# A change to a kernel

A Trainium2 kernel in raw Bass. Each change is traced through the code before it is run; then its result is given, and at the end why.

## The inputs

From the reference program:

~~~python
kernel_name = 'mk_perceiver_d2_seqx_r2_d228d8'
~~~

The reference program's inputs, by name, type and shape:

~~~text
x: float32 [8, 64, 512]
ctx_2048: float32 [8, 1601, 1024]
mask_BxS2_if0: int32 [8, 1601]
L0_xattn_W_in: float32 [512, 512]
L0_xattn_b_in: float32 [512]
L0_xattn_g_res: float32 [512]
L0_xattn_g_init: float32 [1024]
L0_attn_in_proj_w: float32 [2048, 512]
L0_attn_conv_w: float32 [1024, 1, 4]
L0_attn_conv_b: float32 [1024]
L0_attn_x_proj_w: float32 [64, 1024]
L0_attn_dt_proj_w: float32 [1024, 32]
L0_attn_dt_proj_b: float32 [1024]
L0_attn_A_log: float32 [1024, 16]
L0_attn_D: float32 [1024]
L0_attn_out_proj_w: float32 [512, 1024]
L0_ffn_W1: float32 [2048, 512]
L0_ffn_b1: float32 [2048]
L0_ffn_W2: float32 [512, 2048]
L0_ffn_b2: float32 [512]
L1_xattn_Wq: float32 [512, 1024]
L1_xattn_Wkv: float32 [1024, 2048]
L1_xattn_null_kv: float32 [2, 64]
L1_xattn_Wout: float32 [1024, 512]
L1_xattn_ln_scale: float32 [512]
L1_xattn_ln_bias: float32 [512]
L1_attn_W_qkv: float32 [1536, 512]
L1_attn_b_qkv: float32 [1536]
L1_attn_W_out: float32 [512, 512]
L1_attn_b_out: float32 [512]
L1_attn_quantum_weights: float32 [4, 8, 8]
L1_attn_photonic_phases: float32 [16, 512]
L1_attn_entanglement_gates: float32 [3, 8, 4]
L1_attn_superposition_logits: float32 [4]
L1_ffn_w_router: float32 [8, 512]
L1_ffn_w_gate: float32 [1024, 512]
L1_ffn_w_down: float32 [8, 512, 1024]
~~~

## The kernel

This version passes the check below. Parts that the changes do not touch are left out, as marked.

~~~python
import itertools
import math
from contextlib import ExitStack
import numpy as np
import concourse.bass as bass
from concourse import mybir
f32 = mybir.dt.float32
f16 = mybir.dt.float16
bf16 = mybir.dt.bfloat16
i32 = mybir.dt.int32
ALU = mybir.AluOpType
ACT = mybir.ActivationFunctionType
AX = mybir.AxisListType
P = 128
B, S, D = 8, 64, 512
TOK = B * S
NT = TOK // P
DC = D // P
CTX, CW = 1601, 1024
ROUND = 1.5 * 2.0**23
BANK = 512
class Chain:
    def __init__(self, eng, sem):
        self.eng, self.sem, self.n = eng, sem, 0
# ... lines 25 to 32 left out
class Stage:
    def __init__(self, nc, name):
        self.nc, self.name, self.stack, self.held = nc, name, ExitStack(), []
# ... lines 36 to 43 left out
    def sb(self, name, shape, dt=f32):
        return self.stack.enter_context(self.nc.sbuf_tensor(f"{self.name}_{name}", shape, dt))
    def ps(self, name, banks=1, dt=f32):
        return self.stack.enter_context(self.nc.psum_tensor(f"{self.name}_{name}", [P, banks * BANK], dt))
    def sem(self, name):
        self.held.append(self.nc.alloc_semaphore(name=f"{self.name}_{name}"))
        return self.held[-1]
    def sems(self, names):
        return [self.sem(n) for n in names.split()]
    def block(self):
        return self.stack.enter_context(self.nc.Block())
def norm_transpose(nc, name, x, xn, xt, ident, eps, rms_eps=None, gain=None, transpose=True, load=None, vw=None,
                   units=0):
# ... lines 57 to 151 left out
HEADS, DH = 16, 64
PAIRS = HEADS // 2
GROUPS = 2
GP = PAIRS // GROUPS
CC = CW // P
JT = (CTX + P - 1) // P
KEYS = CTX + 1
LAST = CTX - (JT - 1) * P
W_UP = 64.0
FULL = CTX // P
KQ = 4
KN = 201
KN_LAST = KEYS // 2 - (KQ - 1) * KN
# ... lines 165 to 168 left out
    def __init__(self, region):
        self.region, self.at = region, 0
    def take(self, shape, dt=f32):
# ... lines 172 to 180 left out
class ValueWork:
    RING = 3
    SLOTS = 4
    CTX_SLOTS = 3
    TILES = B * FULL + B // 2 + 1
    QUADS = 17
# ... lines 187 to 189 left out
        self.nc, self.io, self.vd = nc, io, vd
        self.wv = [st.sb(f"wv{i}", [P, CC, PAIRS * P], f16) for i in range(2)]
        self.quads = None
        self.quad_out = [outer.sem(f"quad_out{s}") for s in range(4)]
        self.ctx = [[st.sb(f"ctx{s}{i}", [P, CC, P], f16) for i in range(2)] for s in range(self.CTX_SLOTS)]
        self.ring = [st.sb(f"ring{s}", [P, CW]) for s in range(self.RING)]
        self.vst = [st.sb(f"vst{s}", [P, GP, 2, P], f16) for s in range(self.SLOTS)]
        pv = st.ps("pv", 2)
        self.banks = [pv[:, i * BANK:(i + 1) * BANK] for i in range(2)]
        self.it_hi, self.it_lo, self.prod, self.vhi, self.vlo = st.sems("it_hi it_lo prod vhi vlo")
        self.ld = [st.sem(f"ld{s}") for s in range(self.RING)]
# ... lines 201 to 225 left out
        kind, n = self.items[i]
# ... lines 227 to 233 left out
        kind, n = self.items[i]
        if kind in ("weight", "top", "bottom"):
# ... lines 236 to 261 left out
        kind, n = self.items[i]
# ... lines 263 to 275 left out
        kind, n = self.items[i]
# ... lines 277 to 354 left out
        last = max(u for u in range(self.UNITS) if u % self.SLOTS == s)
        engine.wait_ge(self.v_out[s], self.outs_before(last + self.SLOTS))
class QuadWork:
# ... lines 358 to 360 left out
    OF_SUMS = {2: 0, 1: 1, 4: 2, 5: 3}
    BY_POOL = [1, 2, 4, 5]
    BY_DVE = [0, 3, 6]
    OUTS = [(0, 0), (1, 1), (0, 1), (1, 0)]
    OUT_HELD = [2, 3, 0, 1]
# ... lines 366 to 369 left out
        self.nc, self.vw, self.banks, self.moved, self.keys = nc, vw, banks, moved, keys
# ... lines 371 to 380 left out
        self.raws = [r[:, :] for r in vw.ring] + [raw]
        self.sums = st.sb("sums", [P, self.SUMS, half * P])
        self.held = st.sb("held", [P, 4, BANK])
        own = st.sb("parts", [P, self.OWN, 2, half * P], f16)
        self.slots = [own[:, i, :, :] for i in range(self.OWN)]
# ... lines 386 to 393 left out
        self.ld = [st.sem(f"ld_raw{s}") for s in range(self.RAWS)]
# ... lines 395 to 401 left out
        left, right = slice(0, BANK), slice(BANK, 2 * BANK)
        n = 4 * c
        def low(r, temp):
            dve.wait_ge(self.t_hi, n + r + 1)
            nc.vector.scalar_tensor_tensor(self.t[r][:, 1, c, :], temp, W_UP, self.t[r][:, 0, c, :], ALU.mult,
                                           ALU.subtract).then_inc(self.t_lo, 1)
# ... lines 408 to 427 left out
        vw = self.vw
# ... lines 429 to 446 left out
        vw = self.vw
# ... lines 448 to 462 left out
        vw = self.vw
# ... lines 464 to 498 left out
    def high(self, act, i, r):
        o = 7 * i + r
        x = self.source(act, i, r)
        if o >= len(self.slots):
            act.wait_ge(self.s_prod, o - len(self.slots) + 1)
        elif self.free_at[o]:
            act.wait_ge(self.vw.prod, self.free_at[o])
        self.nc.scalar.activation(self.slot(i, r)[:, 0, :], x, ACT.Copy).then_inc(self.op_hi, 1)
    def low(self, dve, i, r):
        x = self.source(dve, i, r)
        dve.wait_ge(self.op_hi, 7 * i + r + 1)
        s = self.slot(i, r)
        self.nc.vector.tensor_tensor(s[:, 1, :], x, s[:, 0, :], ALU.subtract).then_inc(self.op_lo, 1)
# ... lines 512 to 531 left out
    def out_high(self, act, i, k):
        act.wait_ge(self.added, 7 * i + self.OUT_ADDED[k])
        if i:
            act.wait_ge(self.v_out[k], self.outs_before(i, k))
        else:
            self.vw.all_out(act, k)
        self.nc.scalar.activation(self.vw.vst[k][:, :, 0, :], self.result(k),
                                  ACT.Copy).then_inc(self.out_hi, 1)
    def out_low(self, dve, i, k):
        dve.wait_ge(self.out_hi, 4 * i + k + 1)
        self.nc.vector.tensor_tensor(self.vw.vst[k][:, :, 1, :], self.result(k),
                                     self.vw.vst[k][:, :, 0, :], ALU.subtract).then_inc(self.out_lo, 1)
# ... lines 544 to 550 left out
        nc, vw, half = self.nc, self.vw, CC // 2
        left, right = slice(0, BANK), slice(BANK, 2 * BANK)
# ... lines 553 to 584 left out
    def act(self, act):
        keys = self.keys
        for i in range(self.vw.QUADS):
            nxt = range(7) if i + 1 < self.vw.QUADS else ()
# ... lines 589 to 612 stand in the diff
        for i in range(self.vw.QUADS):
            more = i + 1 < self.vw.QUADS
            s, later = divmod(i, 2)
            step = s < keys.STEPS
# ... lines 617 to 645 stand in the diff
    ORDER = [0, 3, 5, 2, 4, 1, 6]
    WIDE = BANK // 2
    STEPS = CC // 2 * 2
    def __init__(self, nc, io, st, tk, raw, moved):
        self.nc, self.io, self.tk, self.moved = nc, io, tk, moved
        self.raw = raw.rearrange("p (k j n) -> p k j n", k=2, j=2)
        self.ld_keyw, self.made, self.hi, self.lo = st.sems("ld_keyw kw_made kw_hi kw_lo")
        w11, w12, w21, w22 = [self.raw[:, i, j, :] for i in range(2) for j in range(2)]
        self.quarters = w11, w12, w21, w22
        self.source = {0: w11, 3: w21, 5: w22, 2: w11, 4: w12, 1: w11, 6: w11}
    def load(self, sp, s):
# ... lines 657 to 672 left out
    def high(self, act, s, n):
        r = self.ORDER[n]
        act.wait_ge(self.made, 4 * s + n - 2)
        self.nc.scalar.activation(self.place(s, r, 0), self.source[r], ACT.Copy, scale=W_UP).then_inc(self.hi, 1)
    def low(self, dve, s, n):
        r = self.ORDER[n]
        dve.wait_ge(self.hi, 7 * s + n + 1)
        self.nc.vector.scalar_tensor_tensor(self.place(s, r, 1), self.source[r], W_UP, self.place(s, r, 0), ALU.mult,
                                            ALU.subtract).then_inc(self.lo, 1)
    def low_given(self, dve, s):
        w11, w12, w21, w22 = self.quarters
        for n in range(3):
            self.low(dve, s, n)
        dve.wait_ge(self.lo, 7 * s + 3)
        self.nc.vector.tensor_tensor(w11, w12, w11, ALU.subtract).then_inc(self.made, 1)
        dve.wait_ge(self.made, 4 * s + 1)
        self.nc.vector.tensor_tensor(w12, w22, w12, ALU.subtract).then_inc(self.made, 1)
# ... lines 690 to 693 left out
    def fourth(self, dve, s):
        w11, w12, w21, w22 = self.quarters
        dve.wait_ge(self.lo, 7 * s + 6)
        self.nc.vector.tensor_tensor(w11, w21, w11, ALU.subtract).then_inc(self.made, 1)
# ... lines 698 to 701 left out
def depool_stream(nc, io, k, vw, x, xn, xt, region):
# ... lines 703 to 706 left out
    PT = (CTX + P - 1) // P
    with Stage(nc, "dp") as st:
        lens_i = st.sb("lens_i", [P, PT, B], i32)
        carve = Carve(region)
# ... lines 711 to 872 left out
NQ = 8
# ... lines 874 to 877 left out
        carve = Carve(region)
# ... lines 879 to 884 left out
        def load(sp):
            for c in range(DC):
                sp.dma_start(w[:, c, :], io.in_proj[:, c, :]).then_inc(ld_wc[c], 16)
# ... lines 888 to 892 left out
    HALF = TOK // 2
    def __init__(self, io, keep, r1):
        self.io = io
# ... lines 896 to 920 left out
        banks = vw.banks
        vw.banks = banks + [proj[:, i * BANK:(i + 1) * BANK] for i in (2, 3)]
# ... lines 923 to 1055 left out
    vw.banks = banks
def mamba_scan(nc, io, k, vw, xa, delta, a_neg, work, bc):
    HALF, UNITS_PER_STEP, UNITS_BEHIND = bc.HALF, 5, 4
    NB = HALF // S
    STEPS = 2 * EC
# ... lines 1061 to 1069 left out
        banks = vw.banks
        vw.banks = banks + [more[:, i * BANK:(i + 1) * BANK] for i in range(2)]
# ... lines 1072 to 1147 left out
    vw.banks = banks
# ... lines 1149 to 1152 left out
        skipped, gated, out_ready, added = st.sems("skipped gated out_ready added")
# ... lines 1154 to 1192 left out
def bitnet(nc, io, k, vw, x, xn, xt, r1, region):
    with Stage(nc, "bn") as st:
        w = r1
        ld_w = [st.sem(f"ld_w{i}") for i in range(2)]
        def load(sp):
            sp.dma_start(w, io.w1.rearrange("p c n -> p (c n)")).then_inc(ld_w[0], 16)
        norm_transpose(nc, "n2", x, xn, xt, k.ident, 1e-5, transpose=False, load=load, vw=vw, units=2)
        carve = Carve(region)
# ... lines 1201 to 1345 left out
        def _(pe):
# ... lines 1347 to 1399 left out
            first(3)
            vw.pe(pe, 4)
# ... lines 1402 to 1408 stand in the diff
        ld_w = st.sem("ld_w")
        def load(sp):
            sp.dma_start(w, io.w_q).then_inc(ld_w, 16)
        norm_transpose(nc, "n3", x, xn, xt, k.ident, 1e-5, load=load, vw=vw, units=2)
        p_q = st.ps("p_q", 4)
        q_ready, q_high, q_low, moved = st.sems("q_ready q_high q_low moved")
        banks = [p_q[:, i * BANK:(i + 1) * BANK] for i in range(4)]
        keys = KeyWeights(nc, io, st, tk, region[:, 24 * 512:28 * 512].bitcast(f32), moved)
        quads = vw.quads = QuadWork(nc, vw, st, region, banks + vw.banks, moved, keys)
        block = st.block()
        REST = vw.left()
        LAST_UNITS = REST - PAIRS
# ... lines 1421 to 1428 stand in the diff
        def _(g):
            quads.pool(g)
# ... lines 1431 to 1461 left out
        def _(dve):
# ... lines 1463 to 1468 left out
            for g in range(GROUPS):
                nc.vector.tensor_copy(q_parts[:, :, g, 1, :, :],
                                      q[:, 1, g * GP:(g + 1) * GP, :].rearrange("p c (b s) -> p b c s", b=B))\
                    .then_inc(moved, 1)
            vw.dve(dve, LAST_UNITS - 2)
            quads.begin_dve(dve)
# ... lines 1475 to 1487 stand in the diff
    OUT_HELD = [2, 3, 0, 1]
    OUT_ADDED = [6, 9, 12, 14]
    ADDS = [(1, 2, 1), (0, 1, 2), (2, 2, 3), (3, 0, 4), (1, 1, 4), (0, 0, 5), (1, 1, 6)]
    ADD_AT = {(0, 0): 0, (0, 1): 1, (1, 0): 2, (1, 1): 3, (2, 0): 4, (2, 1): 5, (3, 0): 6, (4, 0): 7, (3, 1): 8, (4, 1): 9,
              (5, 0): 10, (5, 1): 11, (6, 0): 12, (6, 1): 13}
# ... lines 1493 to 1511 stand in the diff
        if i >= self.QUADS:
            return
        if i:
# ... lines 1515 to 1548 stand in the diff
        self.low_of_sum(g, i, 2)
# ... lines 1550 to 1560 stand in the diff
        g.wait_ge(self.op_hi, 7 * i + r + 1)
        s = self.slot(i, r)
        g.tensor_tensor(s[:, 1, :], x, s[:, 0, :], ALU.subtract).then_inc(self.s_lo, 1)
    def high(self, act, i, r):
# ... lines 1565 to 1567 left out
        before = 7 * i + r - self.SLOTS
# ... lines 1569 to 1571 left out
    def low(self, dve, i, r):
        if i >= self.QUADS:
            return
        x = self.source(dve, i, r)
        dve.wait_ge(self.op_hi, 7 * i + r + 1)
        s = self.slot(i, r)
        self.nc.vector.tensor_tensor(s[:, 1, :], x, s[:, 0, :], ALU.subtract).then_inc(self.op_lo, 1)
# ... lines 1579 to 1610 left out
    def add(self, dve, i, n, h):
# ... lines 1612 to 1616 left out
        if i and n in self.OVER_OUT:
            dve.wait_ge(self.out_lo, 4 * (i - 1) + self.OVER_OUT[n])
        m = 14 * i + 2 * r + h
        dve.wait_ge(self.prod, m + 1)
        w = self.wide(i)
# ... lines 1622 to 1679 stand in the diff
        banks = p_s[:, :].rearrange("p (a n) -> p a n", n=BANK)
        def scores(h):
            a, w, _ = COLS_OF[h]
# ... lines 1683 to 1745 stand in the diff
                b, p = divmod(f, PAIRS)
                if f:
                    g.wait_ge(q_ready, 2 * f)
                if f >= 2:
                    g.wait_ge(scored, 2 * f - 2)
                for h in range(2):
                    g.tensor_copy(q_diag[f % 2][h * DH:(h + 1) * DH, :, h * S:(h + 1) * S],
                                  q_parts[h * DH:(h + 1) * DH, b, p // GP, :, p % GP, :]).then_inc(q_ready, 1)
# ... lines 1754 to 1766 stand in the diff
                    g.wait_ge(kw.s_lo, min(4 * (i + 1) + 2 * later, 4 * kw.QUADS))
                    diagonal(f + 1)
                    g.wait_ge(q_ready, 2 * f + 4)
                if t < PARTS and not later:
                    kw.sums_first(g, i + 1)
                elif t < PARTS:
                    kw.sums_second(g, i + 1)
        @block.tensor
# ... lines 1775 to 1792 stand in the diff
                G, p = divmod(f, GP)
# ... lines 1794 to 1803 stand in the diff
                    w = tile_rows(j) + (j == JT - 1)
# ... lines 1805 to 1807 left out
                    for i, h in enumerate(heads):
                        last = nc.tensor.matmul(o[i][:, 0:S], v[0:w, j, 1, h], a[0:w, 0, j, h], start=False,
                                                stop=(j == JT - 1))
                        if j == JT - 1:
# ... lines 1812 to 1827 stand in the diff
                act.wait_ge(max_done, f + 1)
                if f:
                    act.wait_ge(wl_done, f)
                for h in range(2):
                    nc.scalar.activation(probs[:, COLS_OF[h][2]].rearrange("p (a n) -> p a n", n=COLS_OF[h][1]), scores(h),
                                         ACT.Exp, bias=nbias, scale=1.0 / (8 * W_UP),
# ... lines 1834 to 1866 stand in the diff
        @block.vector
        def _(dve):
            def peak_of(f):
                for h in range(2):
                    dve.wait_ge(scored, 2 * f + h + 1)
                    nc.vector.tensor_reduce(peak[:, h:h + 1], scores(h), AX.XY, ALU.max).then_inc(peak_done, 1)
                dve.wait_ge(peak_done, 2 * f + 2)
                nc.vector.tensor_scalar(nbias, peak[:, 0:1], peak[:, 1:2], -1.0 / (8 * W_UP),
                                        ALU.max, ALU.mult).then_inc(max_done, 1)
            def inverse(f):
                dve.wait_ge(exp_done, 2 * f + 2)
                nc.vector.tensor_scalar(rsum[:, 0:1], rsum[:, 0:1], rsum[:, 1:2], 1.0 / P_UP, ALU.add,
                                        ALU.mult).then_inc(sum_done, 1)
                dve.wait_ge(sum_done, f + 1)
                nc.vector.reciprocal(rinv, rsum[:, 0:1]).then_inc(inv_done, 1)
            def weights_low(f):
# ... lines 1883 to 1889 stand in the diff
                b, g = divmod(G, GROUPS)
                dve.wait_ge(av_done, 2 * (G + 1) * GP)
                dve.wait_ge(q_ready, 2 * (G + 1) * GP)
                both = p_o[:, :].rearrange("p (c l s) -> p l c s", l=2, s=S)
                o = o_t[:, b, g * GP:(g + 1) * GP, :]
                nc.vector.tensor_scalar(o, both[:, 0, :, :], 1.0 / (W_UP * P_UP), None, ALU.mult).then_inc(o_first, 1)
                dve.wait_ge(o_first, G + 1)
                nc.vector.scalar_tensor_tensor(o, both[:, 1, :, :], 1.0 / (W_UP * P_UP), o, ALU.mult,
                                               ALU.add).then_inc(o_copied, 1)
# ... lines 1899 to 1945 stand in the diff
    with Stage(nc, "co") as st:
        w = st.sb("w", [P, PAIRS, D])
        scale, bias = st.sb("scale", [P, D]), st.sb("bias", [P, D])
# ... lines 1949 to 2065 left out
        spare = n_all[:, :, :].rearrange("p a n -> p (a n)")
        wide = [spare[:, i * BANK:(i + 1) * BANK] for i in range(4)]
# ... lines 2068 to 2087 left out
        var_ready, root_ready, xn_ready, xt_ready, xt_done, ld_w, ld_s, ld_v, ld_o, made, chain, gc = st.sems(
            "var_ready root_ready xn_ready xt_ready xt_done ld_w ld_s ld_v ld_o made chain gc")
        p_ready, raw_done, sq_done, n_ready, root_done, inv_done, r_ready, n_done = st.sems(
            "p_ready raw_done sq_done n_ready root_done inv_done r_ready n_done")
# ... lines 2092 to 2441 left out
            def exps(a):
                act.wait_ge(diffed, a + 1)
                if a:
                    act.wait_ge(wn_done, a)
                for c in range(CIRC):
                    nc.scalar.activation(e[:, c, :], pat[:, a, :], ACT.Exp, scale=kappa[:, c:c + 1]).then_inc(e_done, 1)
# ... lines 2448 to 2565 left out
            def inverse():
                dve.wait_ge(root_done, 1)
                c.link(nc.vector.tensor_scalar(root, root, 1e-12, None, ALU.max))
                nc.vector.reciprocal(inv, root).then_inc(inv_done, 1)
# ... lines 2570 to 2755 left out
NE = 8
CAP = math.ceil(TOK / NE * 1.25)
HW = 2 * D
WC = HW // P
def experts(nc, io, k, x, xn, xt):
    with Stage(nc, "ex") as st:
        RING = 3
# ... lines 2763 to 2769 left out
        def load(sp):
            sp.dma_start(w_r[:, :, :], io.w_r).then_inc(ld_r, 16)
            sp.dma_start(w_g[:, :, :], io.w_g).then_inc(ld_g, 16)
            for e in range(RING):
                load_down(sp, e)
# ... lines 2775 to 2781 left out
        upto, slots = st.sb("upto", [P, P]), st.sb("slots", [P, CAP])
        before = st.sb("before", [P, NE, NE])
        gate, mask, rank, pos, comb = [st.sb(n, [P, NT, NE]) for n in "gate mask rank pos comb".split()]
        more, same = st.sb("more", [P, NT, NE, NE]), st.sb("same", [P, NT, NE, NE])
        one = st.sb("one", [P, 3, NT])
# ... lines 2787 to 2792 left out
        HALF = NE * CAP // 2
# ... lines 2794 to 2946 left out
def build(nc, io):
    with ExitStack() as stack:
        def sb(name, shape, dt=f32):
            return stack.enter_context(nc.sbuf_tensor(name, shape, dt))
        x = sb("x", [P, NT, D])
        work = sb("work", [P, NT * D + DC * TOK])
        xn = work[:, 0:NT * D].rearrange("p (t d) -> p t d", d=D)
        xt = work[:, NT * D:].rearrange("p (c t) -> p c t", t=TOK)
# ... lines 2955 to 2978 left out
        q_parts = work[:, :].bitcast(f16).rearrange("p (b g l c s) -> p b g l c s", b=B, g=GROUPS, l=2, c=GP)
        o_t = work[:, :].rearrange("p (b c s) -> p b c s", b=B, c=PAIRS)
        with Stage(nc, "early") as early:
            r1 = early.sb("r1", [P, DC * HID])[:, :]
# ... lines 2983 to 2995 stand in the diff
        with Stage(nc, "end") as st:
# ... lines 2997 to 3001 left out
def more_data(a, data, rows, columns):
# ... lines 3003 to 3013 left out
    data["null_k"] = np.tile(a["L1_xattn_null_kv"][0], 2)[:, None]
    data["null_v"] = np.tile(a["L1_xattn_null_kv"][1], P // DH)[None]
    keys = np.zeros((B, KQ, 2, KN, CW), np.float32)
# ... lines 3017 to 3023 left out
    whole = np.zeros((B, JT * P, CW), np.float32)
# ... lines 3025 to 3049 left out
def kernel(**inputs):
# ... lines 3051 to 3075 left out
    io = Namespace()
    arrays = {}
    for name, v in data.items():
        v = np.ascontiguousarray(v)
        arrays[f"in_{name}"] = v
# ... lines 3081 to 3087 stand in the diff
    got = run_bass_kernel_spmd(nc, [arrays], core_ids=[0]).results[0]["out"]
    return got.transpose(1, 0, 2).reshape(B, S, D)
~~~

## The check

Each version is built for the chip and then run in the instruction-level simulator with its race detector on. The run must end, and the outputs must be finite and agree with the reference within bounds. A version can fail by a data race, a semaphore race, a deadlock, NaN or inf, wrong values, a read of memory that it has not written, or a refusal by the build. The simulator fills memory that was never written with NaN and refuses most reads of bytes that still belong to an earlier tile.

## Change 1, to the kernel above

~~~diff
--- before.py
+++ after.py
@@ -589,24 +589,24 @@
             s, later = divmod(i, 2)
             step = s < keys.STEPS
             self.keep(act, i)
+            for r in nxt[0:3]:
+                self.high(act, i + 1, r)
+            if step and later:
+                keys.high(act, s, 3)
+                keys.high(act, s, 4)
+            self.out_high(act, i, 0)
+            for r in nxt[3:5]:
+                self.high(act, i + 1, r)
+            self.out_high(act, i, 1)
             if step and not later:
                 keys.high_given(act, s)
             elif step:
-                keys.high(act, s, 3)
-                keys.high(act, s, 4)
-            for r in nxt[0:3]:
-                self.high(act, i + 1, r)
-            self.out_high(act, i, 0)
-            if step and later:
                 keys.high(act, s, 5)
-            for r in nxt[3:5]:
-                self.high(act, i + 1, r)
-            self.out_high(act, i, 1)
-            if step and later:
-                keys.high(act, s, 6)
             for r in nxt[5:7]:
                 self.high(act, i + 1, r)
             self.out_high(act, i, 2)
+            if step and later:
+                keys.high(act, s, 6)
             self.out_high(act, i, 3)
     def dve(self, dve):
         keys = self.keys
@@ -617,29 +617,29 @@
             if more:
                 self.low(dve, i + 1, 0)
             self.add(dve, i, 0)
-            if step and not later:
-                keys.low_given(dve, s)
-            elif step:
+            self.add(dve, i, 1)
+            if step and later:
                 keys.low(dve, s, 3)
                 keys.low(dve, s, 4)
                 keys.second(dve, s)
-            self.add(dve, i, 1)
             self.add(dve, i, 2)
             self.out_low(dve, i, 0)
-            if step and later:
-                keys.low(dve, s, 5)
-                keys.fourth(dve, s)
             if more:
                 self.low(dve, i + 1, 3)
             self.add(dve, i, 3)
             self.add(dve, i, 4)
             self.out_low(dve, i, 1)
-            if step and later:
-                keys.low(dve, s, 6)
+            if step and not later:
+                keys.low_given(dve, s)
+            elif step:
+                keys.low(dve, s, 5)
+                keys.fourth(dve, s)
             if more:
                 self.low(dve, i + 1, 6)
             self.add(dve, i, 5)
             self.out_low(dve, i, 2)
+            if step and later:
+                keys.low(dve, s, 6)
             self.add(dve, i, 6)
             self.out_low(dve, i, 3)
 class KeyWeights:
@@ -1402,7 +1402,7 @@
             for t in range(NT):
                 second(t)
 P_UP = 4096.0
-def queries(nc, io, k, vw, x, xn, xt, q_parts, region, tk):
+def queries(nc, io, k, vw, x, xn, xt, q_parts, region, tk, first_raw, x_saved, ld_first):
     with Stage(nc, "cq") as st:
         carve = Carve(region)
         w, q = carve.take([P, DC, PAIRS * P]), carve.take([P, 2, PAIRS, TOK], f16)
@@ -1421,8 +1421,11 @@
         assert vw.at["pe"] == vw.before_queries, vw.at
         @block.sync
         def _(sp):
+            sp.dma_start(io.x_kept, x[:, :, :]).then_inc(x_saved, 16)
             vw.sp(sp, PAIRS)
             quads.begin_sp(sp)
+            sp.wait_ge(x_saved, 16)
+            sp.dma_start(first_raw, io.ctx_k[0, 0, 0, :, :]).then_inc(ld_first, 16)
             vw.sp(sp, LAST_UNITS)
             quads.sp(sp)
         @block.gpsimd
@@ -1475,13 +1478,12 @@
             vw.dve(dve, 2)
             quads.dve(dve)
 class KeyWork:
-    SLOTS = 9
-    STAGED = 3
+    SLOTS = 8
     BANKS = 3
     QUADS = B * KQ
     HALF = CC // 2
     WIDE = HALF * KN
-    OF_SUMS = {2: 0, 1: 1, 4: 2, 5: 3}
+    OF_SUMS = {2: 0, 4: 1, 1: 2, 5: 3}
     BY_POOL = [1, 2, 4, 5]
     BY_DVE = [0, 3, 6]
     OUTS = [(0, 0), (1, 1), (0, 1), (1, 0)]
@@ -1493,19 +1495,31 @@
     AFTER = [None, 0, 0, 1, 1, 3, 4]
     READ = [None, 0, 1, 2, 4, 5, 6]
     OVER_OUT = {0: 4, 1: 3, 3: 2}
-    def __init__(self, nc, io, st, kd, tk, rest, banks):
-        self.nc, self.io, self.kd, self.tk, self.banks = nc, io, kd, tk, banks
+    def __init__(self, nc, io, st, tk, rest, first_raw, ld_first, scored, banks):
+        self.nc, self.io, self.tk, self.banks, self.scored = nc, io, tk, banks, scored
         carve = Carve(rest)
-        self.raws = [carve.take([P, 2, self.WIDE]) for t in range(2)]
-        self.slots = [carve.take([P, 2, self.WIDE], f16) if s < 6 else st.sb(f"slot{s}", [P, 2, self.WIDE], f16)[:, :, :]
-                      for s in range(self.SLOTS)]
-        self.staged = [st.sb(f"k_out{s}", [P, self.HALF, 2, KN], f16)[:, :, :, :] for s in range(self.STAGED)]
-        self.sums = st.sb("sums", [P, 2, self.WIDE])
+        self.raws = [first_raw.rearrange("p (h n) -> p h n", h=2), carve.take([P, 2, self.WIDE])]
+        self.slots = [carve.take([P, 2, self.WIDE], f16) for s in range(self.SLOTS)]
+        self.spare = carve.take([P, 2, P], f16)
+        self.sum = st.sb("sum", [P, self.WIDE])
         self.held = st.sb("held", [P, 4, self.HALF, KN])
+        store = st.sb("store", [P, 4 * PAIRS * 4 * KN], f16)
+        self.store = store[:, :].rearrange("p (a b c d e t l n) -> p a b c d e t l n", a=2, b=2, c=2, d=2, e=2, t=2, l=2)
         self.s_made, self.op_hi, self.op_lo, self.s_lo, self.prod, self.copied, self.added, self.out_hi, self.out_lo, \
-            self.out_clear = st.sems("s_made op_hi op_lo s_lo prod copied added out_hi out_lo out_clear")
-        self.ld = [st.sem(f"ld_raw{t}") for t in range(2)]
-        self.k_out = [st.sem(f"k_landed{s}") for s in range(self.STAGED)]
+            self.null_in = st.sems("s_made op_hi op_lo s_lo prod copied added out_hi out_lo null_in")
+        self.ld = [ld_first, st.sem("ld_raw1")]
+    def cell(self, b, p, q):
+        if b == 0:
+            return KQ * p + q
+        return self.cell(b - 1, 2 * q + p // GP, p % GP)
+    def keys_of(self, b, p, q):
+        n = self.cell(b, p, q)
+        return self.store[(slice(None),) + tuple(n >> k & 1 for k in (4, 3, 2, 1, 0))]
+    def cells(self, b, g, q):
+        first, by_one, by_two = [self.cell(b, g * GP + j, q) for j in (0, 1, 2)]
+        one, two = (by_one - first).bit_length() - 1, (by_two - first).bit_length() - 1
+        v = self.store[(slice(None),) + tuple(slice(None) if k in (one, two) else first >> k & 1 for k in (4, 3, 2, 1, 0))]
+        return v if two > one else v.rearrange("p a b t l n -> p b a t l n")
     def wide(self, i):
         return KN if i % KQ < KQ - 1 else KN_LAST
     def load(self, sp, i):
@@ -1515,34 +1529,33 @@
             sp.wait_ge(self.op_lo, 3 * i)
             sp.wait_ge(self.s_lo, 4 * i)
         for t in range(2):
-            sp.dma_start(self.raws[t][:, :, :].rearrange("p h n -> p (h n)"),
-                         self.io.ctx_k[i // KQ, i % KQ, t, :, :]).then_inc(self.ld[t], 16)
-    def clear_out(self, g):
-        for o in self.staged:
-            g.memset(o, 0.0).then_inc(self.out_clear, 1)
+            if i or t:
+                sp.dma_start(self.raws[t].rearrange("p h n -> p (h n)"),
+                             self.io.ctx_k[i // KQ, i % KQ, t, :, :]).then_inc(self.ld[t], 16)
     def slot(self, i, r):
         return self.slots[(7 * i + r) % self.SLOTS]
     def source(self, engine, i, r):
         if r in self.OF_SUMS:
             n = self.OF_SUMS[r]
             engine.wait_ge(self.s_made, 4 * i + n + 1)
-            return self.raws[1][:, 0, :] if n == 2 else self.sums[:, n % 3, :]
+            return [self.sum[:, :], self.raws[1][:, 0, :], self.raws[0][:, 0, :], self.raws[0][:, 1, :]][n]
         t, h = {0: (0, 0), 3: (0, 1), 6: (1, 1)}[r]
         engine.wait_ge(self.ld[t], 16 * (i + 1))
         return self.raws[t][:, h, :]
     def sums_first(self, g, i):
         if i >= self.QUADS:
             return
-        s, (a, b) = self.sums, self.raws
+        s, (a, b) = self.sum[:, :], self.raws
         for t in range(2):
             g.wait_ge(self.ld[t], 16 * (i + 1))
         if i:
             g.wait_ge(self.s_lo, 4 * i)
-        g.tensor_tensor(s[:, 0, :], b[:, 0, :], b[:, 1, :], ALU.add).then_inc(self.s_made, 1)
+        g.tensor_tensor(s, b[:, 0, :], b[:, 1, :], ALU.add).then_inc(self.s_made, 1)
         g.wait_ge(self.s_made, 4 * i + 1)
-        g.tensor_tensor(s[:, 1, :], s[:, 0, :], a[:, 0, :], ALU.subtract).then_inc(self.s_made, 1)
+        g.tensor_tensor(b[:, 0, :], a[:, 0, :], b[:, 0, :], ALU.subtract).then_inc(self.s_made, 1)
         g.wait_ge(self.s_made, 4 * i + 2)
-        g.tensor_tensor(b[:, 0, :], a[:, 0, :], b[:, 0, :], ALU.subtract).then_inc(self.s_made, 1)
+        g.wait_ge(self.op_lo, 3 * i + 1)
+        g.tensor_tensor(a[:, 0, :], s, a[:, 0, :], ALU.subtract).then_inc(self.s_made, 1)
         g.wait_ge(self.s_made, 4 * i + 3)
         self.low_of_sum(g, i, 1)
         g.wait_ge(self.s_lo, 4 * i + 1)
@@ -1550,11 +1563,13 @@
     def sums_second(self, g, i):
         if i >= self.QUADS:
             return
+        a = self.raws[0]
         g.wait_ge(self.s_lo, 4 * i + 2)
         self.low_of_sum(g, i, 4)
         g.wait_ge(self.s_lo, 4 * i + 3)
-        g.tensor_tensor(self.sums[:, 0, :], self.raws[0][:, 1, :], self.sums[:, 1, :], ALU.subtract)\
-            .then_inc(self.s_made, 1)
+        g.wait_ge(self.op_lo, 3 * i + 2)
+        g.tensor_tensor(a[:, 1, :], a[:, 1, :], a[:, 0, :], ALU.subtract).then_inc(self.s_made, 1)
+        g.wait_ge(self.s_made, 4 * i + 4)
         self.low_of_sum(g, i, 5)
     def low_of_sum(self, g, i, r):
         x = self.source(g, i, r)
@@ -1622,58 +1637,52 @@
         self.nc.vector.tensor_tensor(self.part(out, h, w), self.bank(m), self.part(other, h, w), ALU.add)\
             .then_inc(self.added, 1)
     def result(self, i, k):
-        return self.held[:, self.OUT_HELD[k], :, 0:self.wide(i)]
+        return self.held[:, self.OUT_HELD[k], :, 0:self.keys_in(i, k)].rearrange("p (a b) n -> p a b n", a=2)
+    def keys_in(self, i, k):
+        return self.wide(i) - (i % KQ == KQ - 1 and self.OUTS[k][0])
     def out_place(self, i, k, l):
-        return self.staged[(4 * i + k) % self.STAGED][:, :, l, 0:self.wide(i)]
+        t, g = self.OUTS[k]
+        return self.cells(i // KQ, g, i % KQ)[:, :, :, t, l, 0:self.keys_in(i, k)]
     def out_high(self, act, i, k):
         act.wait_ge(self.added, 14 * i + self.OUT_ADDED[k])
-        n = 4 * i + k
-        if n >= self.STAGED:
-            act.wait_ge(self.k_out[n % self.STAGED], 16 * (n // self.STAGED))
-        else:
-            act.wait_ge(self.out_clear, self.STAGED)
+        b, q = divmod(i, KQ)
+        if b:
+            act.wait_ge(self.scored, 2 * ((b - 1) * PAIRS + 2 * q + self.OUTS[k][1] + 1))
         self.nc.scalar.activation(self.out_place(i, k, 0), self.result(i, k), ACT.Copy).then_inc(self.out_hi, 1)
     def out_low(self, dve, i, k):
         dve.wait_ge(self.out_hi, 4 * i + k + 1)
         self.nc.vector.tensor_tensor(self.out_place(i, k, 1), self.result(i, k), self.out_place(i, k, 0), ALU.subtract)\
             .then_inc(self.out_lo, 1)
-    def out(self, sp, i, k):
-        sp.wait_ge(self.out_lo, 4 * i + k + 1)
-        t, g = self.OUTS[k]
-        n = 4 * i + k
-        sp.dma_start(self.kd[i // KQ, i % KQ, t, g * GP:(g + 1) * GP, :, :].rearrange("c p n -> p c n"),
-                     self.staged[n % self.STAGED].rearrange("p c l n -> p c (l n)")).then_inc(self.k_out[n % self.STAGED], 16)
-    def landed(self, sp, b):
-        last = 4 * KQ * (b + 1)
-        for s in range(self.STAGED):
-            sp.wait_ge(self.k_out[s], 16 * len(range(s, last, self.STAGED)))
-def attend(nc, io, k, q_parts, o_t, vd, kd, tk, rest, quads):
+    def null_key(self, dve, i, nk):
+        if i % KQ == KQ - 1:
+            for g in range(2):
+                o = self.cells(i // KQ, g, KQ - 1)[:, :, :, 1, :, KN_LAST - 1]
+                self.nc.vector.tensor_copy(o, nk[:, None, None, :].to_broadcast([P, 2, 2, 2])).then_inc(self.null_in, 1)
+def attend(nc, io, k, x, q_parts, o_t, vd, tk, rest, first_raw, ld_first, quads):
     with Stage(nc, "ca") as st:
         p_k = st.ps("p_k", KeyWork.BANKS)
-        kw = KeyWork(nc, io, st, kd, tk, rest, [p_k[:, i * BANK:(i + 1) * BANK] for i in range(KeyWork.BANKS)])
+        scored = st.sem("scored")
+        kw = KeyWork(nc, io, st, tk, rest, first_raw, ld_first, scored, [p_k[:, i * BANK:(i + 1) * BANK] for i in range(KeyWork.BANKS)])
         probs = st.sb("probs", [P, KEYS])
         parts = st.sb("parts", [P, 2, JT * P], f16)
-        vals = [st.sb(f"vals{s}", [P, JT, 2, P], f16) for s in range(2)]
-        turned = [st.sb(f"turned{s}", [P, 2, JT, P], f16) for s in range(2)]
-        keys = [st.sb(f"keys{s}", [P, 2 * KQ, 2, KN], f16) for s in range(2)]
-        q_diag = [st.sb(f"q_diag{s}", [P, 2, P], f16) for s in range(2)]
-        nk, nk_parts = st.sb("nk", [P, 1]), st.sb("nk_parts", [P, 2], f16)
-        nv, nv_parts = st.sb("nv", [1, P]), st.sb("nv_parts", [1, 2, P], f16)
+        vals = st.sb("vals", [P, JT, 2, P], f16)
+        turned = st.sb("turned", [P, 2, JT, P], f16)
+        q_diag = [st.sb("q_diag", [P, 2, P], f16), kw.spare]
+        nk_parts = st.sb("nk_parts", [P, 2], f16)
+        left = x[:, :, :].rearrange("p t d -> p (t d)")[:, CC * KN:]
+        nk, nv, nv_parts = left[:, 0:1], left[0:1, 2:P + 2], left[0:1, P + 2:2 * P + 2].bitcast(f16).rearrange("p (l f) -> p l f", l=2)
         small = st.sb("small", [P, 6])
         peak, nbias, rsum, rinv = small[:, 0:2], small[:, 2:3], small[:, 3:5], small[:, 5:6]
         p_s = st.ps("p_s", KQ)
         p_o = st.ps("p_o")
-        scored, peak_done, max_done, exp_done, sum_done, inv_done, wh_done, wl_done, av_done, o_copied, \
-            q_zero, q_ready, pad_zero, ld_null, null_high, null_low, null_set, key_set, o_first = \
-            st.sems("scored peak_done max_done exp_done sum_done inv_done wh_done wl_done av_done o_copied "
-                    "q_zero q_ready pad_zero ld_null null_high null_low null_set key_set o_first")
-        ld_v = [st.sem(f"ld_v{s}") for s in range(2)]
-        ld_k = [st.sem(f"ld_k{s}") for s in range(2)]
-        t_done = [st.sem(f"t_done{s}") for s in range(2)]
+        peak_done, max_done, exp_done, sum_done, inv_done, wh_done, wl_done, av_done, o_copied, \
+            q_zero, q_ready, pad_zero, ld_null, null_high, null_low, null_set, o_first, x_back, ld_v, t_done = \
+            st.sems("peak_done max_done exp_done sum_done inv_done wh_done wl_done av_done o_copied "
+                    "q_zero q_ready pad_zero ld_null null_high null_low null_set o_first x_back ld_v t_done")
         block = st.block()
         NF = B * PAIRS
         PARTS = 2 * kw.QUADS
-        BEHIND = 2 * KQ + 1
+        BEHIND = 2 * KQ
         STEPS = NF + BEHIND
         COLS_OF = [(slice(0, KQ - 1), 2 * KN, slice(0, (KQ - 1) * 2 * KN)),
                    (slice(KQ - 1, KQ), 2 * KN_LAST, slice((KQ - 1) * 2 * KN, KEYS))]
@@ -1683,63 +1692,44 @@
             return banks[:, a, 0:w]
         @block.sync
         def _(sp):
-            def load_keys(f):
-                b, p = divmod(f, PAIRS)
-                if p == 0:
-                    kw.landed(sp, b)
-                if f >= 2:
-                    sp.wait_ge(scored, 2 * (f - 1))
-                o = keys[f % 2]
-                source = kd[b, :, :, p, :, :].rearrange("q t p n -> p (q t) n")
-                sp.dma_start(o[:, 0:2 * KQ - 1, :, :].rearrange("p a l n -> p a (l n)"), source[:, 0:2 * KQ - 1, :])\
-                    .then_inc(ld_k[f % 2], 16)
-                sp.dma_start(o[:, 2 * KQ - 1, :, 0:KN_LAST - 1],
-                             source[:, 2 * KQ - 1, :].rearrange("p (l n) -> p l n", l=2)[:, :, 0:KN_LAST - 1])\
-                    .then_inc(ld_k[f % 2], 16)
             def load_values(f):
                 b, p = divmod(f, PAIRS)
-                if f >= 2:
-                    sp.wait_ge(av_done, 2 * (f - 1))
-                v = vals[f % 2]
-                sp.dma_start(v[:, 0:FULL, :, :].rearrange("p j l f -> p j (l f)"),
-                             vd[b, p, 0:FULL * P, :, :].rearrange("(j k) l f -> k j (l f)", k=P)).then_inc(ld_v[f % 2], 16)
-                sp.dma_start(v[0:LAST, FULL, :, :].rearrange("p l f -> p (l f)"),
-                             vd[b, p, FULL * P:CTX, :, :].rearrange("k l f -> k (l f)")).then_inc(ld_v[f % 2], 16)
+                if f:
+                    sp.wait_ge(av_done, 2 * f)
+                sp.dma_start(vals[:, 0:FULL, :, :].rearrange("p j l f -> p j (l f)"),
+                             vd[b, p, 0:FULL * P, :, :].rearrange("(j k) l f -> k j (l f)", k=P)).then_inc(ld_v, 16)
+                sp.dma_start(vals[0:LAST, FULL, :, :].rearrange("p l f -> p (l f)"),
+                             vd[b, p, FULL * P:CTX, :, :].rearrange("k l f -> k (l f)")).then_inc(ld_v, 16)
             def turn(f, l):
                 if f == 0:
                     sp.wait_ge(pad_zero, 1)
-                if f >= 2:
-                    sp.wait_ge(av_done, 2 * (f - 1))
+                else:
+                    sp.wait_ge(av_done, 2 * f)
                 sp.wait_ge(wl_done if l else wh_done, f + 1)
-                sp.dma_start(turned[f % 2][:, l, :, :], parts[:, l, :], transpose=True).then_inc(t_done[f % 2], 16)
+                sp.dma_start(turned[:, l, :, :], parts[:, l, :], transpose=True).then_inc(t_done, 16)
             kw.load(sp, 0)
-            sp.dma_start(nk[:, :], io.null_k).then_inc(ld_null, 16)
-            sp.dma_start(nv[:, :], io.null_v).then_inc(ld_null, 16)
+            sp.dma_start(nk, io.null_k).then_inc(ld_null, 16)
+            sp.dma_start(nv, io.null_v).then_inc(ld_null, 16)
             kw.load(sp, 1)
             quads.drain(sp)
             load_values(0)
-            load_values(1)
             sp.wait_ge(null_low, 2)
-            for s in range(2):
-                sp.dma_start(vals[s][LAST:LAST + 1, FULL, :, :], nv_parts[:, :, :]).then_inc(null_set, 16)
+            sp.dma_start(vals[LAST:LAST + 1, FULL, :, :], nv_parts).then_inc(null_set, 16)
             for t in range(STEPS):
                 f, (i, later) = t - BEHIND, divmod(t, 2)
-                if t and not later:
+                if not later:
                     kw.load(sp, i + 1)
-                if 0 <= f + 1 < NF:
-                    load_keys(f + 1)
-                if t < PARTS and later:
-                    kw.out(sp, i, 0)
+                if t == PARTS:
+                    sp.wait_ge(kw.op_lo, 3 * kw.QUADS)
+                    sp.wait_ge(kw.s_lo, 4 * kw.QUADS)
+                    sp.wait_ge(null_set, 16)
+                    sp.dma_start(x[:, :, :], io.x_kept).then_inc(x_back, 16)
+                if f >= 1:
+                    load_values(f)
                 if f >= 0:
                     turn(f, 0)
                     turn(f, 1)
-                if t < PARTS and later:
-                    kw.out(sp, i, 1)
-                    kw.out(sp, i, 2)
-                if 2 <= f + 1 < NF:
-                    load_values(f + 1)
-                if t < PARTS and later:
-                    kw.out(sp, i, 3)
+            sp.wait_ge(x_back, 16)
         @block.gpsimd
         def _(g):
             def diagonal(f):
@@ -1754,13 +1744,11 @@
             kw.sums_first(g, 0)
             kw.sums_second(g, 0)
             g.wait_ge(kw.s_lo, 4)
-            kw.clear_out(g)
             for s in range(2):
                 g.memset(q_diag[s][:, :, :], 0.0).then_inc(q_zero, 1)
             g.memset(parts[:, :, KEYS:], 0.0).then_inc(pad_zero, 1)
             g.wait_ge(q_zero, 2)
             g.wait_ge(pad_zero, 1)
-            g.wait_ge(kw.out_clear, kw.STAGED)
             for t in range(STEPS):
                 f, (i, later) = t - BEHIND, divmod(t, 2)
                 if 0 <= f + 1 < NF:
@@ -1775,18 +1763,19 @@
         def _(pe):
             def score(f):
                 pe.wait_ge(q_ready, 2 * f + 2)
-                pe.wait_ge(ld_k[f % 2], 32 * (f // 2 + 1))
-                if f == 0:
-                    pe.wait_ge(key_set, 2)
-                else:
+                if f:
                     pe.wait_ge(exp_done, 2 * f)
-                q, x = q_diag[f % 2], keys[f % 2]
+                b, p = divmod(f, PAIRS)
+                if p == 0:
+                    pe.wait_ge(kw.out_lo, 4 * KQ * (b + 1))
+                    pe.wait_ge(kw.null_in, 2 * (b + 1))
+                q = q_diag[f % 2]
                 for n in range(KQ):
-                    w = KN if n < KQ - 1 else KN_LAST
+                    w, x = KN if n < KQ - 1 else KN_LAST, kw.keys_of(b, p, n)
                     o = p_s[:, n * BANK:n * BANK + 2 * w].rearrange("p (a n) -> p a n", n=w)
-                    nc.tensor.matmul(o, q[:, 0, :], x[:, 2 * n:2 * n + 2, 0, 0:w], start=True, stop=False)
-                    nc.tensor.matmul(o, q[:, 0, :], x[:, 2 * n:2 * n + 2, 1, 0:w], start=False, stop=False)
-                    last = nc.tensor.matmul(o, q[:, 1, :], x[:, 2 * n:2 * n + 2, 0, 0:w], start=False, stop=True)
+                    nc.tensor.matmul(o, q[:, 0, :], x[:, :, 0, 0:w], start=True, stop=False)
+                    nc.tensor.matmul(o, q[:, 0, :], x[:, :, 1, 0:w], start=False, stop=False)
+                    last = nc.tensor.matmul(o, q[:, 1, :], x[:, :, 0, 0:w], start=False, stop=True)
                     if n >= KQ - 2:
                         last.then_inc(scored, 1)
             def attend_to(f):
@@ -1794,10 +1783,10 @@
                 if G and p == 0:
                     pe.wait_ge(o_copied, G)
                 if f == 0:
-                    pe.wait_ge(null_set, 32)
-                pe.wait_ge(ld_v[f % 2], 32 * (f // 2 + 1))
-                pe.wait_ge(t_done[f % 2], 32 * (f // 2 + 1))
-                v, a = vals[f % 2], turned[f % 2]
+                    pe.wait_ge(null_set, 16)
+                pe.wait_ge(ld_v, 32 * (f + 1))
+                pe.wait_ge(t_done, 32 * (f + 1))
+                v, a = vals, turned
                 heads = [slice(h * DH, (h + 1) * DH) for h in range(2)]
                 o = [p_o[h, 2 * p * S:2 * (p + 1) * S] for h in heads]
                 for j in range(JT):
@@ -1812,16 +1801,19 @@
                             last.then_inc(av_done, 1)
             for t in range(STEPS + 1):
                 f = t - BEHIND
+                if t < PARTS:
+                    for n in range(3):
+                        kw.pe(pe, 7 * t + n)
                 if 0 <= f < NF:
                     score(f)
                 if t < PARTS:
-                    for n in range(3):
-                        kw.pe(pe, 7 * t + n)
+                    kw.pe(pe, 7 * t + 3)
+                    kw.pe(pe, 7 * t + 4)
                 if f >= 1:
                     attend_to(f - 1)
                 if t < PARTS:
-                    for n in range(3, 7):
-                        kw.pe(pe, 7 * t + n)
+                    kw.pe(pe, 7 * t + 5)
+                    kw.pe(pe, 7 * t + 6)
         @block.scalar
         def _(act):
             def exps(f):
@@ -1834,33 +1826,35 @@
                                          accum_out=rsum[:, h:h + 1]).then_inc(exp_done, 1)
             def weights_high(f):
                 if f:
-                    act.wait_ge(t_done[(f - 1) % 2], 32 * ((f - 1) // 2 + 1))
+                    act.wait_ge(t_done, 32 * f)
                 act.wait_ge(exp_done, 2 * f + 2)
                 act.wait_ge(inv_done, f + 1)
                 nc.scalar.activation(parts[:, 0, 0:KEYS], probs[:, :], ACT.Copy, scale=rinv).then_inc(wh_done, 1)
             for r in range(7):
                 kw.high(act, 0, r)
             act.wait_ge(ld_null, 32)
-            nc.scalar.activation(nk_parts[:, 0:1], nk[:, :], ACT.Copy, scale=W_UP).then_inc(null_high, 1)
-            nc.scalar.activation(nv_parts[:, 0, :], nv[:, :], ACT.Copy, scale=W_UP).then_inc(null_high, 1)
+            nc.scalar.activation(nk_parts[:, 0:1], nk, ACT.Copy, scale=W_UP).then_inc(null_high, 1)
+            nc.scalar.activation(nv_parts[:, 0, :], nv, ACT.Copy, scale=W_UP).then_inc(null_high, 1)
             for t in range(STEPS):
                 f, (i, later) = t - BEHIND, divmod(t, 2)
                 if t < PARTS and not later:
                     kw.keep(act, i, 0)
                     kw.keep(act, i, 1)
-                if f >= 0:
-                    exps(f)
-                    weights_high(f)
-                if t < PARTS and not later:
                     kw.high(act, i + 1, 0)
-                    kw.high(act, i + 1, 1)
-                    kw.high(act, i + 1, 2)
                 elif t < PARTS:
                     kw.out_high(act, i, 0)
                     kw.high(act, i + 1, 3)
                     kw.high(act, i + 1, 4)
                     kw.out_high(act, i, 1)
-                    kw.high(act, i + 1, 5)
+                if f >= 0:
+                    exps(f)
+                if t < PARTS:
+                    kw.high(act, i + 1, 5 if later else 1)
+                if f >= 0:
+                    weights_high(f)
+                if t < PARTS and not later:
+                    kw.high(act, i + 1, 2)
+                elif t < PARTS:
                     kw.out_high(act, i, 2)
                     kw.high(act, i + 1, 6)
                     kw.out_high(act, i, 3)
@@ -1883,7 +1877,7 @@
                 dve.wait_ge(inv_done, f + 1)
                 dve.wait_ge(wh_done, f + 1)
                 if f:
-                    dve.wait_ge(t_done[(f - 1) % 2], 32 * ((f - 1) // 2 + 1))
+                    dve.wait_ge(t_done, 32 * f)
                 nc.vector.scalar_tensor_tensor(parts[:, 1, 0:KEYS], probs[:, :], rinv, parts[:, 0, 0:KEYS],
                                                ALU.mult, ALU.subtract).then_inc(wl_done, 1)
             def leave(G):
@@ -1899,47 +1893,50 @@
             for r in kw.BY_DVE:
                 kw.low(dve, 0, r)
             dve.wait_ge(null_high, 2)
-            nc.vector.scalar_tensor_tensor(nk_parts[:, 1:2], nk[:, :], W_UP, nk_parts[:, 0:1], ALU.mult,
+            nc.vector.scalar_tensor_tensor(nk_parts[:, 1:2], nk, W_UP, nk_parts[:, 0:1], ALU.mult,
                                            ALU.subtract).then_inc(null_low, 1)
-            nc.vector.scalar_tensor_tensor(nv_parts[:, 1, :], nv[:, :], W_UP, nv_parts[:, 0, :], ALU.mult,
+            nc.vector.scalar_tensor_tensor(nv_parts[:, 1, :], nv, W_UP, nv_parts[:, 0, :], ALU.mult,
                                            ALU.subtract).then_inc(null_low, 1)
             dve.wait_ge(null_low, 2)
-            for s in range(2):
-                nc.vector.tensor_copy(keys[s][:, 2 * KQ - 1, :, KN_LAST - 1], nk_parts[:, :]).then_inc(key_set, 1)
             for t in range(STEPS + 1):
                 f, (i, later) = t - BEHIND, divmod(t, 2)
-                quad = t < PARTS
-                if 0 <= f < NF:
-                    peak_of(f)
-                if quad and later:
+                quad, pair = t < PARTS, 0 <= f < NF
+                if quad and not later:
+                    kw.add(dve, i, 0, 0)
+                    kw.low(dve, i + 1, 0)
+                elif quad:
                     kw.add(dve, i, 2, 1)
-                if 0 <= f < NF:
-                    inverse(f)
-                if quad and later:
                     kw.add(dve, i, 3, 0)
                     kw.add(dve, i, 4, 0)
-                if 0 <= f < NF:
+                    kw.low(dve, i + 1, 3)
+                    kw.out_low(dve, i, 0)
+                    kw.add(dve, i, 3, 1)
+                    kw.add(dve, i, 4, 1)
+                if pair:
+                    peak_of(f)
+                if quad and not later:
+                    kw.add(dve, i, 0, 1)
+                elif quad:
+                    kw.add(dve, i, 5, 0)
+                    kw.out_low(dve, i, 1)
+                if pair:
+                    inverse(f)
+                if quad and not later:
+                    kw.add(dve, i, 1, 0)
+                elif quad:
+                    kw.add(dve, i, 5, 1)
+                if pair:
                     weights_low(f)
                 if quad and not later:
-                    kw.add(dve, i, 0, 0)
-                    kw.add(dve, i, 0, 1)
-                    kw.low(dve, i + 1, 0)
-                    kw.add(dve, i, 1, 0)
                     kw.add(dve, i, 1, 1)
                     kw.add(dve, i, 2, 0)
                 elif quad:
-                    kw.add(dve, i, 3, 1)
-                    kw.add(dve, i, 4, 1)
-                    kw.out_low(dve, i, 0)
-                    kw.low(dve, i + 1, 3)
-                    kw.out_low(dve, i, 1)
-                    kw.add(dve, i, 5, 0)
-                    kw.add(dve, i, 5, 1)
                     kw.out_low(dve, i, 2)
+                    kw.add(dve, i, 6, 0)
                     kw.low(dve, i + 1, 6)
-                    kw.add(dve, i, 6, 0)
                     kw.add(dve, i, 6, 1)
                     kw.out_low(dve, i, 3)
+                    kw.null_key(dve, i, nk_parts)
                 if f >= 1 and (f - 1) % GP == GP - 1:
                     leave((f - 1) // GP)
 def project_out(nc, io, k, x, o_t):
@@ -2983,13 +2980,15 @@
             region = early.sb("region", [P, REGION], f16)[:, :]
             tk = [(r1.bitcast(f16)[:, r * 4096:(r + 1) * 4096] if r < 4 else region[:, (r - 4) * 4096:(r - 3) * 4096])
                   .rearrange("p (l c n) -> p l c n", l=2, c=CC // 2) for r in range(7)]
+            x_saved, ld_first = early.sems("x_saved ld_first")
+            first_raw = x[:, :, :].rearrange("p t d -> p (t d)")[:, 0:CC * KN]
             with Stage(nc, "vw") as st:
                 vw = ValueWork(nc, io, st, early, io.vd, 123)
                 depool_stream(nc, io, k, vw, x, xn, xt, region)
                 mamba(nc, io, k, vw, x, xn, xt, work[:, :], r1, region)
                 bitnet(nc, io, k, vw, x, xn, xt, r1, region)
-                queries(nc, io, k, vw, x, xn, xt, q_parts, region, tk)
-            attend(nc, io, k, q_parts, o_t, io.vd, io.kd, tk, region[:, 24 * 512:], vw.quads)
+                queries(nc, io, k, vw, x, xn, xt, q_parts, region, tk, first_raw, x_saved, ld_first)
+            attend(nc, io, k, x, q_parts, o_t, io.vd, tk, region[:, 24 * 512:], first_raw, ld_first, vw.quads)
         project_out(nc, io, k, x, o_t)
         head_attention(nc, io, k, x, xn, xt)
         experts(nc, io, k, x, xn, xt)
@@ -3081,7 +3080,7 @@
         io.__dict__[name] = nc.dram_tensor(f"in_{name}", v.shape, mybir.dt.from_np(v.dtype), kind="ExternalInput").ap()
     io.out = nc.dram_tensor("out", (P, NT, D), f32, kind="ExternalOutput").ap()
     io.vd = nc.dram_tensor("vd", (B, PAIRS, JT * P, 2, P), f16, kind="Internal").ap()
-    io.kd = nc.dram_tensor("kd", (B, KQ, 2, PAIRS, P, 2 * KN), f16, kind="Internal").ap()
+    io.x_kept = nc.dram_tensor("x_kept", (P, NT, D), f32, kind="Internal").ap()
     io.v_rows = nc.dram_tensor("v_rows", (TOK, D), f32, kind="Internal").ap()
     io.state_rows = nc.dram_tensor("state_rows", (2, 2, NS, TOK // 2), f32, kind="Internal").ap()
     build(nc, io)
~~~

### Trace

1. Hunks in order.
- QuadWork `act` and `dve`: the KeyWeights steps move later among the quad operations (`made`, `hi`, `lo`).
- `queries`: saves `x` to `io.x_kept`, then loads `first_raw` (inside `x`) on `ld_first`.
- KeyWork constants and `__init__`: 8 slots, one sum buffer, raws[0] inside `x`, and keys in an SBUF `store` in place of DRAM `kd`.
- `load`, `source`, `sums_*`: the transfer (i, t) = (0, 0) is skipped, and sums are made in place in the raws.
- Outputs: go to `cells`, guarded by `scored`; `null_key` is added.
- `attend`: single `vals` and `turned`, BEHIND 8, sync loop rewritten, PE/ACT/DVE orders rewritten.
- `build` and `kernel`: new arguments, `x_kept` replaces `kd`.

2. QuadWork order: can ACT and DVE block each other? `keys.high` for n waits `made >= 4 * s + n - 2`, so n = 3, 4, 5, 6 needs made 1, 2, 3, 4. `low_given` supplies 1 and 2 in the earlier (even) quad, after `out_low(i, 1)`. In the odd quad ACT issues n = 3, 4; DVE runs `low` 3 and 4, then `second`, which by its place supplies 3. `high` 5 comes after `out_high(i, 1)`. DVE's `low` 5 and `fourth` come after `out_low(i, 1)`, and `fourth` supplies 4 before ACT's `high` 6. DVE's `low(dve, i + 1, 6)` needs ACT's r = 6, which sits before `out_high(i, 2)`. No cycle appears in the printed order.

3. Does saving `x` precede overwriting it? SP issues `sp.dma_start(io.x_kept, ...).then_inc(x_saved, 16)`, later `sp.wait_ge(x_saved, 16)`, then the load of `first_raw`. Size: CC * KN = 8 * 201 = 1608 of 2048 columns. `left` has 440 columns, and nk, nv and nv_parts use 258 of them. The Trainium skill's page on DMA says the full increment means all data landed, so the wait orders the save. Readers of `x` in the omitted queries lines cannot be seen.

4. Restoring `x`: at t = 64 SP waits `op_lo` 96, `s_lo` 128 and `null_set` 16. `null_low` 2 was waited on earlier and follows `null_high`, covering nk and nv. `sp.wait_ge(x_back, 16)` ends the stream, so the restore has landed before SP leaves the block.

5. Raw loads, counted by hand. The SP prologue holds `kw.load(sp, 0)`, then the null loads, then the unchanged line `kw.load(sp, 1)`, then `quads.drain(sp)` and `load_values(0)`. The loop formerly had `if t and not later:`; it now has `if not later:` followed by `kw.load(sp, i + 1)`. At t = 0, `divmod(0, 2)` gives i = 0, later = 0, so the call is `kw.load(sp, 1)` again. At t = 2 it is load 2.
Is the second call stopped inside `load`? The body has `if i >= self.QUADS: return`, waits of `op_lo >= 3` and `s_lo >= 4` for i = 1, and `if i or t:` around the transfers. The waits were already met by the first call. Both transfers go out again, into raws[0] and raws[1].

6. Does anything between the two calls wait for the first pair? The printed lines hold `quads.drain(sp)`, value loads and `sp.wait_ge(null_low, 2)`. `null_low` depends on ld_null and on DVE's quad 0 work, not on ld of load 1. `drain` concerns value outputs of the earlier work; it has no visible tie to these ld semaphores. The Trainium skill's page on DMA states that two DMAs on one engine or queue are not ordered in their writes and only the completion semaphore orders them. So two writes of the same SBUF bytes are unordered.

7. Consumers of load 1. Pool waits `self.ld[t], 16 * (i + 1)` = 32 and then, in `sums_first(g, 1)`, reads both raws and overwrites b[:, 0] and a[:, 0]. ACT's `kw.high(act, 1, 0)` at t = 0 also waits only 32. The first call brings ld to 32; the duplicate brings it to 48. Nothing makes the duplicate wait for these reads or in-place writes, nor the readers for the duplicate. The duplicate can rewrite b[:, 0] after Pool made its difference there. This is a data race on SBUF.

8. Further trips. Quad 2 waits for 48, which the duplicate supplies, so its readers can pass before load 2 lands; load 2 would bring 64. From there each consumer runs one load early, and load 2 itself races with readers of quad 2. At 32, increments from two DMAs in flight can also meet the same wait, a semaphore race as secondary symptom. The conflicting writes are the underlying fault.

9. Does the in-place sum order hold otherwise? r = 0 source a[:, 0] is overwritten after `op_lo >= 3 * i + 1`, and DVE's `low` follows `op_hi`. a[:, 1] is overwritten after `3 * i + 2`, the order of BY_DVE = [0, 3, 6]. The single `sum` is rewritten in quad i + 1 after `s_lo >= 4 * i + 4`. Closed.

10. Store reuse: out (b, q, g) waits `scored >= 2 * ((b - 1) * 8 + 2q + g + 1)`. For i = 4: pair 0 for g = 0 and pair 1 for g = 1. At t = 9, f = 1, and PE issues products 0..2 of that step and then `score(1)`, so ACT's wait is reachable. `score` at p = 0 waits `out_lo` 16 * (b + 1) and `null_in` 2 * (b + 1); for b = 0, f = 0 is at t = 8 and quad 3 ends at t = 7. No cycle.

11. PSUM pacing: at an odd t DVE takes products 5, 6, 8, 7, 9 before `peak_of`, and PE issues through 9 before `score`. At an even t it takes 0 before `peak_of`, with PE at 0..2. Three banks suffice there.

12. Single `vals` and `turned`: reloads wait `av_done >= 2 * f`, and the last value row set by `null_set` lies outside `vals[0:LAST, FULL]`. These close.

13. Weighing: the duplicate `kw.load(sp, 1)` at t = 0 is issued on every schedule and comes before any attention pair. The unordered writes to the raws, and against Pool and ACT reads, should be met first as a data race; the semaphore ambiguity on ld is the nearest rival, wrong values would only follow. The forecast is a data race.

Verdict before the run: it fails with a data race (chance of passing: 4 in 100).

### Result

The version failed with a data race.

~~~text
RaceCondition: Single-core race (core 0)
WRITE(x) without proper synchronization with prior op WRITE(x) that updates early_ld_first to 32, but this WRITE only waited on early_ld_first >= 16 since its last clear or decrement (5 increments before that are not counted). Both are SDMA packets (numbered per (queue, engine) ring, over the whole run, in the order their producers registered them): prior is packets on HWDGE queue of SP (qSPDynamicHW) engines 0,1,2,3,4,5,6,7,8,9,10,11,12,13,14,15 (#382 on engine 0); current is packets on HWDGE queue of SP (qSPDynamicHW) engines 0,1,2,3,4,5,6,7,8,9,10,11,12,13,14,15 (#387 on engine 0): same rin [cut]
Prior Instruction I-11500 :  SP DMACopy wait:S[ca_s_lo]>=4 out=[dt.float32@x_set:[[2048, 128], [1, 1608]]] in=[dt.float32@in_ctx_k_set+411648:[[1608, 128], [1, 1608]]] queue=qSPDynamicHW mode=Copy oob_is_err=True cce_op=AluOpType.bypass single_packet=False ant_dge_precooked=True  update:S[early_ld_first]+=16
Current Instruction I-11512 :  SP DMACopy wait:S[ca_s_lo]>=4 out=[dt.float32@x_set:[[2048, 128], [1, 1608]]] in=[dt.float32@in_ctx_k_set+411648:[[1608, 128], [1, 1608]]] queue=qSPDynamicHW mode=Copy oob_is_err=True cce_op=AluOpType.bypass single_packet=False ant_dge_precooked=True  update:S[early_ld_first]+=16
~~~

## Trying a fix

Step 5 found this fault, and step 6 the missing wait. I-11500 and I-11512 both write x from ctx_k offset 411648 = 2 * 128 * 1608, transfer (0, 1, 0); both wait ca_s_lo >= 4. The repair must issue load 1 once; restoring the t test keeps the early prologue load.

~~~diff
--- before.py
+++ after.py
@@ -1718,5 +1718,5 @@
             for t in range(STEPS):
                 f, (i, later) = t - BEHIND, divmod(t, 2)
-                if not later:
+                if t and not later:
                     kw.load(sp, i + 1)
                 if t == PARTS:
~~~

Load 1 now goes out once in the prologue and loads 2 to 31 at even t from 2 to 62, so each ld semaphore reaches 16 * (i + 1) for quad i. load_values has no such overlap, since its loop starts at f = 1. No buffer or wait is added. The risk is a fault hidden behind this early stop: store reuse, the restore of x, slot pacing or PSUM order. The printed waits for these appear closed. Chance of passing: 82 in 100.

The patched version passed the check.

The run confirms that with load 1 issued once, the check finds no further fault; the patched version was not run on a chip. The patch cures the fault. It puts back one line's guard and gives up no printed overlap. By the code, deleting the prologue's `kw.load(sp, 1)` instead would also leave one load. "loads 2 to 31 at even t from 2 to 62" is off: load 31 goes out at t = 60, and the call at t = 62 returns.

## Why change 1 failed

The deciding rule is the DMA page's in the Trainium skill: sharing a queue does not order a later DMA's write after an earlier DMA's write; a wait for the earlier DMA's full completion count does. The waits of load 1 concern quad 0, so they cannot order a repeat of load 1. Before the change `t and` skipped t = 0. The two writes carry equal bytes, but results on a chip would likely be wrong (not run), since the duplicate can undo Pool's in-place sums.

The trace in hindsight. The forecast was right, by the real cause; steps 5 and 6 decided it. Recounted: `op_lo` 96, `s_lo` 128, and 440 columns, of which nk, nv and nv_parts use 257 within the first 258 (column 1 is unused, so step 3's 258 is one too many).

Step 11 misnumbers the products. It counts 2 * n + h, but the code has `m = 14 * i + 2 * r + h`, and r is likely the third entry of `ADDS[n]` (the line that sets it is left out). At an odd t the DVE then takes products 7, 8, 8, 9, 9 before `peak_of`, and at an even t product 2. PE issues 7 to 9 and 0 to 2 before `score`, so the order it found still holds.

Step 6 on `drain`, step 2 on `second` and step 11 on the banks lean on left-out lines. The passing run supports the orders of steps 2 and 9 to 12 in the simulator only. The semaphore ambiguity and the early quad 2 of step 8 are absent from the patched version: load 2 there waits `s_lo` 8, which implies ld 32.

To carry over. When a loop guard that skipped the first trip is removed, list the prologue calls it made room for and check that none is now issued twice, then recount the load semaphore against each consumer's threshold.
